# Two routed low-rank feed-forward layers around causal rotary attention

A Trainium2 kernel in raw Bass, and a series of changes to it. Each change is traced through the code, then its result is given.

The kernel applies a routed low-rank feed-forward layer to 2048 tokens in four chunks of 512, then causal attention over eight pairs of heads, then the feed-forward layer again. The tensor engine multiplies operands split into a high and a low float32r part. The scalar engine writes high parts, table functions and PSUM copies, the vector engine writes low parts, sums and masked products, and Pool takes rotary sine products, low parts and probability scaling. Eight PSUM banks are reused under the names `U` to `OUT1` in the feed-forward layer, and as score, transpose, value and output banks in attention. Every cross-engine order comes from hand-written semaphore counts, one increment per finished piece, and the first four rotary projections overlap the tail of the first feed-forward layer.

## The inputs

The reference program's inputs, by name, type and shape:

~~~text
L0_attn_x: float32 [2, 1024, 256]
L0_attn_wq: float32 [256, 16, 128]
L0_attn_wk: float32 [256, 16, 128]
L0_attn_wv: float32 [256, 16, 128]
L0_attn_wo: float32 [16, 128, 256]
L0_ffn_gate_w: float32 [8, 256]
L0_ffn_w_up: float32 [704, 256]
L0_ffn_w_gate: float32 [704, 256]
L0_ffn_w_down: float32 [256, 704]
L0_ffn_up_A: float32 [8, 16, 256]
L0_ffn_up_B: float32 [8, 704, 16]
L0_ffn_gate_A: float32 [8, 16, 256]
L0_ffn_gate_B: float32 [8, 704, 16]
L0_ffn_down_A: float32 [8, 16, 704]
L0_ffn_down_B: float32 [8, 256, 16]
~~~

## The kernel

This version passes the check below. Parts that the changes do not touch are left out, as marked.

~~~python
from contextlib import ExitStack
import numpy as np
import concourse.bass as bass
from concourse import mybir
ALU = mybir.AluOpType
ACT = mybir.ActivationFunctionType
AX = mybir.AxisListType
F32 = mybir.dt.float32
F32R = mybir.dt.float32r
BF16 = mybir.dt.bfloat16
U32 = mybir.dt.uint32
I32 = mybir.dt.int32
ds = bass.ds
P = 128
BATCH, SEQ, D = 2, 1024, 256
TOKENS = BATCH * SEQ
TILES = TOKENS // P
SEQ_TILES = SEQ // P
KT = D // P
CHUNK = 512
CHUNKS = TOKENS // CHUNK
CT = CHUNK // P
HEADS, HD = 16, 128
PAIRS = HEADS // 2
EXPERTS, RANK, HIDDEN = 8, 16, 704
ER = EXPERTS * RANK
FULL = HIDDEN // P
TAIL = HIDDEN - FULL * P
HT = FULL + 1
ALPHA = 2.0
EPS = 1e-5
SCALE = 1.0 / float(np.sqrt(np.float32(HD)))
MASKED = -1e30
HUGE = 3.0e38
OFF_ROUTE = 0
OFF_A = KT * EXPERTS
BLOCK0 = OFF_A + KT * 2 * ER
BLOCK = 1152
AT_UP, AT_GATE, AT_LORA_UP, AT_LORA_GATE, AT_DOWN_A, AT_DOWN = 0, 256, 512, 640, 768, 896
TAIL_LORA_UP, TAIL_LORA_GATE, TAIL_DOWN_A, TAIL_DOWN, TAIL_DOWN_B = 256, 384, 512, 640, 896
FFN_COLS = BLOCK0 + HT * BLOCK
SPLITS = 1 + HT
EARLY_SPLITS = 4
MASK_ROWS = 4 * EXPERTS
ROUTE_CHAIN, ROUTE_MAX, ROUTE_SHIFTED, ROUTE_SUMMED = 12, 6, 7, 8
EX_M1, EX_D, EX_C1, EX_C2 = range(4)
EX_COLS = 4 * P
UM_UP, UM_UP_STEP, UM_GATE, UM_GATE_STEP = range(4)
U, G, S0, S1, D1, D2, OUT0, OUT1 = range(8)
MASK_BANK, SPREAD_BANKS = S0, [S1, S0, S1, S0]
FIRST_MASK_BANK, FIRST_SPREAD_BANKS = D1, [D2, D1, D2, D1]
LN_BANKS = [(U, G), (S0, S1), (D1, D2), (OUT0, OUT1)]
LOGIT_BANKS = [U, G, D2, U]
TURNED_BANKS = [D1, D1, D1, OUT0]
T_BANK, PV_BANK = 4, 6
FIRST_PROJECTIONS = [U, S0, S1, G]
MISC_BANKS = [1, 3, 7, 3, 7, 7, 7, 7]
UNITS = 4
STEPS = UNITS * SEQ_TILES
T_LAG, PV_LAG, OUT_LAG = 2, 5, 8
ROPE_LAG = 2
PAIR_SPLITS_AT = {"o": 7, "v": 17, "k": 21, "q": 23}
DRAIN_STEPS = OUT_LAG + 1
EARLY_NORMS = 3
STATS_AT, STATS_STEP = [-11, -6, 6], [1, 1, 0]
NORM_AT, TURN_AT = [-1, 2, 7], [2, 3, 8]
DRAIN_SPLIT_AT, DRAIN_SPLITS = 3, EARLY_SPLITS
GROUPS_AT = [0, 1, 2, 3, 4, 6, 8, 10]
UNIT_GROUPS = 12
KINDS = ["v", "k", "q", "o"]
RAW_OF = {"k": 0, "q": 1, "v": 2, "o": 2}
# ... lines 72 to 79 left out
def build(nc, x_in, ffn_w, expand_w, attn_w, rope_w, out):
    with ExitStack() as ctx:
        def sem(name):
            return ctx.enter_context(nc.semaphore(name))
        def sbuf(stack, name, shape, dt=F32):
            return stack.enter_context(nc.sbuf_tensor(name, shape, dt))
# ... lines 86 to 96 left out
        ps = ctx.enter_context(nc.psum_tensor("ps", [P, 8, 512], F32))
# ... lines 98 to 245 left out
        def need(eng, semaphore, count):
            if not isinstance(count, int) or count > 0:
                eng.wait_ge(semaphore, count)
        def low(eng, dst, src, high):
            return eng.tensor_tensor(dst, src, high.bitcast(F32), ALU.subtract)
        def logitsT(c):
            return (up_act, hid)[c // 2][0:EXPERTS, c % 2, :]
        def rope_low_part(eng, index, u, k):
            eng.wait_ge(proj_high, index + 1)
            h, l = ((k_h, k_l), (q_h, q_l))[k % 2]
            cols = slice(512 * (k // 2), 512 * (k // 2) + 512)
            low(eng, l[u % 2][:, cols], rot[:, k % 2], h[u % 2][:, cols]).then_inc(proj_ready, 1)
# ... lines 258 to 270 left out
        def in_block(w, m, at, cols=P):
            at += BLOCK0 + BLOCK * m
            return w[:, at:at + cols]
# ... lines 274 to 279 left out
        def stage(g, m):
            return HT * g + m
# ... lines 282 to 330 left out
        def score_view(slot, i):
            n = P * (i + 1)
            if n <= 512:
                return ps[:, 2 * slot:2 * slot + 1, 0:n], 1, n
            return ps[:, 2 * slot:2 * slot + 2, 0:n // 2], 2, n // 2
# ... lines 336 to 382 left out
        def _(pool):
# ... lines 384 to 392 left out
            def layer_norm(n, k=0):
                pool.wait_ge(ln_var, n + 1)
                pool.tensor_tensor(rstd[:, k], var_eps[:, k], minus_half[:], ALU.pow).then_inc(ln_rstd, 1)
            def split_ffn(f, n):
                pool.wait_ge(w_high, SPLITS * f + n + 1)
                at = block_cols(n)
                low(pool, w_l[:, at], w_in[:, at], w_h[:, at]).then_inc(w_ready, 1)
# ... lines 400 to 432 left out
            def ffn(f):
                if f == 0:
                    for c in range(CHUNKS):
                        layer_norm(c, c % 2)
                        if c == CHUNKS - 2:
                            split_ffn(f, 0)
                else:
                    layer_norm(2 * CHUNKS + EARLY_NORMS, EARLY_NORMS % 2)
                    pool.wait_ge(y_added, 8 * PAIRS)
                pool.iota(expert_i[:], pattern=[[1, EXPERTS]], base=0, channel_multiplier=0).then_inc(route_whole, 1)
                if f == 0:
                    for n in range(1, EARLY_SPLITS):
                        split_ffn(f, n)
                router(f)
                for s in range(4):
                    um_low_part(CHUNKS * f, s)
                for c in range(CHUNKS):
                    ffn_chunk(f, c)
            def rope_sin(index, ch):
                pool.wait_ge(proj_swapped, index + 1)
                need(pool, proj_rot, index)
                pool.tensor_tensor(rot_sin[:], swapped[:], rope[:, 1, 512 * ch:512 * ch + 512], ALU.mult)\
                    .then_inc(proj_sin, 1)
            def attention(p, first, last):
                for t in range(STEPS + (DRAIN_STEPS if last else 0)):
                    q, s = tile_at(p, t - 1)
                    if s < STEPS and not (first and t == 0):
                        n = P * (s % SEQ_TILES + 1)
                        pool.wait_ge(inv_done, STEPS * q + s + 1)
                        pool.nop(nofuse=True)
                        pool.tensor_scalar(probs[s % 4][:, 0:n], probs[s % 4][:, 0:n], inv_sum[:, s % 4:s % 4 + 1], 1.0,
                                           ALU.mult, ALU.mult).then_inc(probs_ready, 1)
                    side = side_work(p, t, first, last)
                    if side and side[0] == "proj":
                        rope_sin(side[2], side[3] // 2)
                    turn = rotation_to_end(p, t, first, last)
                    if turn:
                        rope_low_part(pool, turn[2], turn[1], turn[3])
                    if last:
                        for c in range(EARLY_NORMS):
                            if t == STEPS + STATS_AT[c] + CT * STATS_STEP[c] + 1:
                                layer_norm(2 * CHUNKS + c, c % 2)
                        if 0 <= t - STEPS - DRAIN_SPLIT_AT - 1 < DRAIN_SPLITS:
                            split_ffn(1, t - STEPS - DRAIN_SPLIT_AT - 1)
            ffn(0)
            pool.wait_ge(rope_loaded, 16)
            rope_sin(0, 0)
            rope_low_part(pool, 0, 0, 0)
            rope_sin(1, 0)
            layer_norm(2 * CHUNKS - 1)
            rope_sin(2, 1)
            rope_sin(3, 1)
            attention(0, True, False)
            for p in range(1, PAIRS - 1):
                attention(p, False, False)
            attention(PAIRS - 1, False, True)
            ffn(1)
        @block.scalar
        def _(act):
            def split_ffn(f, n):
                act.wait_ge(w_loaded[n], 16 * (f + 1))
                at = block_cols(n)
                act.activation(w_h[:, at], w_in[:, at], ACT.Copy).then_inc(w_high, 1)
            def keep_logits(f, c):
                act.wait_ge(logitsT_done, 4 * f + c + 1)
                act.activation(logitsT(c), ps[0:EXPERTS, LOGIT_BANKS[c], :], ACT.Copy).then_inc(logitsT_kept, 1)
            def layer_norm_high(n, c, banks=(OUT0, OUT1)):
                for kt in range(KT):
# ... lines 501 to 503 left out
            def mask_high_part(g, bank):
                act.wait_ge(mask_turned, g + 1)
                act.activation(maskT_h[:], ps[:, bank, :], ACT.Copy).then_inc(mask_high, 1)
            def keep_spread(g, e, banks):
                act.wait_ge(spread_done, 4 * g + e + 1)
                act.activation(spread[:, g % 2, e], ps[:, banks[e], :], ACT.Copy).then_inc(spread_kept, 1)
            def um_high_part(g, s):
                act.wait_ge(um_raw, 4 * g + s + 1)
                act.activation(um_h[:, g % 2, s], part_sum[:, s % 2], ACT.Copy).then_inc(um_high, 1)
            def first_setup(g):
                mask_high_part(g, FIRST_MASK_BANK)
# ... lines 515 to 534 left out
            def mixed_high_part(g, m):
# ... lines 536 to 538 left out
                need(act, mixed_used, x)
                act.activation(mixed_h[0:rows], mixed[0:rows], ACT.Copy).then_inc(mixed_high, 1)
            def dm_high_part(g):
                act.wait_ge(dm_raw, g + 1)
                act.activation(dm_h[:], part_sum[:, 0], ACT.Copy).then_inc(dm_high, 1)
            def ffn_chunk(f, c):
                g = CHUNKS * f + c
                ahead = c < CHUNKS - 1
                for m in range(HT):
# ... lines 548 to 560 left out
                    else:
# ... lines 562 to 564 left out
                        if f == 0 and not ahead:
                            split_pair("q", 0)
                            act.wait_ge(mixed_used, stage(g, FULL))
                            swap_halves(0, FIRST_PROJECTIONS[0])
                        silu(g, m, 1)
# ... lines 570 to 576 left out
                        um_high_part(g + 1, UM_UP_STEP)
                    if c == 0 and EARLY_SPLITS + m < SPLITS:
                        split_ffn(f, EARLY_SPLITS + m)
                    hid_high_part(g, m, 1)
                    if c > 0 and m == 0:
                        dm_high_part(g - 1)
                    mixed_high_part(g, m)
                if not ahead and f == 0:
                    act.activation(table_scratch[:], minus_half[:, 0:1], ACT.Exp)
                    swap_halves(1, FIRST_PROJECTIONS[1])
                if not ahead:
                    dm_high_part(g)
            def ffn(f):
                if f == 0:
                    for c in range(CHUNKS):
                        layer_norm_high(c, c, LN_BANKS[c])
                        split_ffn(f, c)
                        if c > 0:
                            keep_logits(f, c - 1)
                else:
                    layer_norm_high(2 * CHUNKS + EARLY_NORMS - 1, EARLY_NORMS - 1, LN_BANKS[EARLY_NORMS - 1])
                    act.wait_ge(y_added, 8 * PAIRS)
                    for c in range(EARLY_NORMS):
                        keep_logits(f, c)
                    layer_norm_high(2 * CHUNKS + EARLY_NORMS, EARLY_NORMS, LN_BANKS[EARLY_NORMS])
                keep_logits(f, CHUNKS - 1)
                act.wait_ge(expand_loaded, 16 * (f + 1))
                act.activation(expand[:].rearrange("p a b -> p (a b)"), expand_raw[:], ACT.Copy).then_inc(expand_ready, 1)
                act.wait_ge(route_chain, ROUTE_CHAIN * f + ROUTE_SHIFTED)
                act.activation(route[:], route[:], ACT.Exp).then_inc(route_exp, 1)
                act.activation(table_scratch[:], minus_half[:, 0:1], ACT.Silu)
                first_setup(CHUNKS * f)
                for c in range(CHUNKS):
                    ffn_chunk(f, c)
            def split_pair(kind, p):
                act.wait_ge(wa_loaded[kind], 16 * (p + 1))
                if kind in "kq":
                    need(act, proj_done, 16 * p - (kind == "k"))
                elif kind == "v":
                    need(act, v_done, 8 * p)
                else:
                    need(act, y_done, 8 * p)
                act.activation(wa_h[kind][:].rearrange("p a b -> p (a b)"), w_raw[RAW_OF[kind]][:], ACT.Copy)\
                    .then_inc(wa_high[kind], 1)
            def swap_halves(index, bank):
                act.wait_ge(proj_cos, index + 1)
                need(act, proj_sin, index)
                act.activation(swapped[0:64], ps[64:128, bank, :], ACT.Copy)
                act.activation(swapped[64:128], ps[0:64, bank, :], ACT.Copy).then_inc(proj_swapped, 1)
            def rope_high(index, u, k):
                act.wait_ge(proj_rot, index + 1)
                h = (k_h, q_h)[k % 2]
                act.activation(h[u % 2][:, 512 * (k // 2):512 * (k // 2) + 512], rot[:, k % 2], ACT.Copy)\
                    .then_inc(proj_high, 1)
            def value_high(index, b, k, bank):
                act.wait_ge(v_done, index + 1)
                act.activation(v_h[:, b, 2 * k:2 * k + 2, :].rearrange("p a b -> p (a b)"), ps[:, bank, :],
                               ACT.Copy).then_inc(v_high, 1)
            def attention(p, first, last):
                for t in range(STEPS + (DRAIN_STEPS if last else 0)):
                    tile = tile_of_step(p, t, T_LAG + 1, first)
                    if tile:
# ... lines 639 to 641 left out
                        for n, (slot, count) in enumerate(tile_groups(i)):
                            act.wait_ge(turned, groups_before(q, s) + n + 1)
                            bank = T_BANK + (GROUPS_AT[i] + n) % 2
                            act.activation(pT_h[i // 2 % 2][:, slot:slot + count, half:half + P],
                                           ps[:, bank, 0:P * count].rearrange("p (a b) -> p a b", a=count),
                                           ACT.Copy).then_inc(pT_high, 1)
                    turn = rotation_to_end(p, t, first, last)
                    if turn:
                        rope_high(turn[2], turn[1], turn[3])
                    chunk = chunk_of_step(p, t, PV_LAG + 1, first)
                    if chunk:
                        u, c, index, _, _ = chunk
                        dst = oA_h[:, 256 * c:256 * c + 256] if u % 2 == 0 else oB_h[:, c % 2]
                        act.wait_ge(pv_done, index + 1)
                        act.activation(dst, ps[:, PV_BANK, 0:256], ACT.Copy).then_inc(o_high, 1)
                    side = side_work(p, t, first, last)
                    if side and side[0] == "v":
# ... lines 659 to 676 left out
                    if last:
                        for c in range(EARLY_NORMS):
                            if t == STEPS + TURN_AT[c] + 1:
                                layer_norm_high(2 * CHUNKS + c, c, LN_BANKS[c])
                        if 0 <= t - STEPS - DRAIN_SPLIT_AT < DRAIN_SPLITS:
                            if t == STEPS + DRAIN_SPLIT_AT:
                                act.wait_ge(scores_done, STEPS * PAIRS)
                            split_ffn(1, t - STEPS - DRAIN_SPLIT_AT)
            ffn(0)
            rope_high(0, 0, 0)
            rope_high(1, 0, 1)
            swap_halves(2, FIRST_PROJECTIONS[2])
            act.wait_ge(out_done, 2 * CHUNKS)
            split_pair("v", 0)
            swap_halves(3, FIRST_PROJECTIONS[3])
            attention(0, True, False)
            for p in range(1, PAIRS - 1):
                attention(p, False, False)
            attention(PAIRS - 1, False, True)
            ffn(1)
        @block.vector
        def _(dve):
            def layer_norm_stats(n, c, k=0):
                for tt in range(CT):
                    tile_stats(c, tt, k, tt == CT - 1)
                aggregate(n, k)
            def tile_stats(c, tt, k, is_last):
                ins = dve.bn_stats(stats[:, k, tt, :], x_sb[:, ds(CT * c + tt, 1), :].rearrange("p a d -> p (a d)"))
                if is_last:
                    ins.then_inc(ln_stats, 1)
            def aggregate(n, k):
# ... lines 708 to 712 left out
                dve.wait_ge(ln_aggr, n + 1)
                dve.tensor_scalar(var_eps[:, k], mean_var[:, k, :, 1], EPS, None, ALU.add).then_inc(ln_var, 1)
            def layer_norm(n, c, k=0, dst=xn, ahead=0, tiles=range(CT)):
                if tiles[0] == 0:
                    dve.wait_ge(ln_rstd, n + 1)
                    need(dve, xn_turned, KT * (n - ahead))
                for tt in tiles:
                    ins = dve.tensor_scalar(dst[:, tt, :], x_sb[:, ds(CT * c + tt, 1), :].rearrange("p a d -> p (a d)"),
                                            mean_var[:, k, tt, 0:1], rstd[:, k, tt:tt + 1], ALU.subtract, ALU.mult)
                if tiles[-1] == CT - 1:
                    ins.then_inc(xn_ready, 1)
# ... lines 724 to 781 left out
            def update_x(g, c, banks=(0, 1)):
                for k in banks:
                    dve.wait_ge(out_done, 2 * g + (k + 1))
                    tiles = x_sb[:, ds(CT * c + 2 * k, 2), :].rearrange("p a d -> p (a d)")
                    dve.scalar_tensor_tensor(out=tiles, in0=ps[:, OUT0 + k, :], scalar=0.5, in1=tiles,
                                             op0=ALU.mult, op1=ALU.add).then_inc(x_updated, 1)
# ... lines 788 to 793 left out
            def mask_low_rank(g, s):
                dve.wait_ge(low_rank, 2 * g + s // 2 + 1)
                dve.wait_ge(spread_kept, 4 * g + s % 2 + 1)
                need(dve, um_low, 4 * g + s - 1)
                dve.tensor_tensor(part_sum[:, s % 2], ps[:, S1 if s < UM_GATE else S0, :], spread[:, g % 2, s % 2],
                                  ALU.mult).then_inc(um_raw, 1)
            def weigh_gate(g, m, j):
                x = stage(g, m)
                need(dve, mixed_done, x)
                if m == 0:
                    dve.wait_ge(spread_kept, 4 * g + EX_C1 + j + 1)
                if m < FULL:
                    if m > 0:
                        dve.wait_ge(hid_low, 2 * FULL * g + 2 * m - 1 + j)
                    dve.wait_ge(gate_done, 2 * FULL * g + 2 * m + j + 1)
                    dve.tensor_tensor(hid[:, j], ps[:, G, :], spread[:, g % 2, EX_C1 + j], ALU.mult)\
                        .then_inc(gate_weighed, 1)
                else:
                    dve.wait_ge(hid_low, 2 * FULL * g + 2 * m - 1 + j)
                    dve.wait_ge(up_done, 2 * x + j + 1)
                    dve.tensor_tensor(hid[0:TAIL, j], ps[TAIL:2 * TAIL, G, :], spread[TAIL:2 * TAIL, g % 2, EX_C1 + j],
                                      ALU.mult).then_inc(gate_weighed, 1)
            def hidden(g, m, j):
                rows = P if m < FULL else TAIL
                x = stage(g, m)
                dve.wait_ge(gate_weighed, 2 * x + j + 1)
                dve.wait_ge(silu_done, 2 * x + j + 1)
                dve.tensor_tensor(hid[0:rows, j], up_act[0:rows, j], hid[0:rows, j], ALU.mult).then_inc(hid_done, 1)
            def mix(g, m):
                rows = P if m < FULL else TAIL
# ... lines 824 to 827 left out
                else:
                    need(dve, tail_low, 3 * g)
                dve.tensor_tensor(mixed[0:rows], hid[0:rows, 0], hid[0:rows, 1], ALU.add).then_inc(mixed_done, 1)
            def tail_hid_low(g, j):
                dve.wait_ge(hid_high, 2 * stage(g, FULL) + j + 1)
                low(dve, hid_h[TAIL:P, j], hid[0:TAIL, j], hid_h[0:TAIL, j]).then_inc(tail_low, 1)
            def tail_mixed_low(g):
                dve.wait_ge(mixed_high, stage(g, FULL) + 1)
                low(dve, mixed_h[TAIL:P], mixed[0:TAIL], mixed_h[0:TAIL]).then_inc(tail_low, 1)
            def dm_part(g, j):
                dve.wait_ge(hid_used, 2 * stage(g, FULL) + j + 1)
                if j == 0:
                    dve.tensor_tensor(part_sum[:, 0], ps[:, D1, :], spread[:, g % 2, EX_M1], ALU.mult).then_inc(dm_parts, 1)
                else:
                    dve.scalar_tensor_tensor(out=part_sum[:, 1], in0=spread[:, g % 2, EX_D], scalar=0.0, in1=ps[:, D2, :],
                                             op0=ALU.max, op1=ALU.mult).then_inc(dm_parts, 1)
            def dm_sum(g):
                dve.wait_ge(dm_parts, 2 * g + 2)
                dve.tensor_tensor(part_sum[:, 0], part_sum[:, 0], part_sum[:, 1], ALU.add).then_inc(dm_raw, 1)
            def dm_low_part(g):
                dve.wait_ge(dm_high, g + 1)
                low(dve, dm_l[:], part_sum[:, 0], dm_h[:]).then_inc(dm_low, 1)
            def first_setup(g):
                pad_mask(g, 0)
                mask_low_part(g, FIRST_MASK_BANK)
                for s in range(4):
                    mask_low_rank(g, s)
            def ffn_chunk(f, c):
                g = CHUNKS * f + c
                ahead = c < CHUNKS - 1
                norm = f == 0 and c > 0
                for m in range(HT):
                    if ahead and m == 0:
                        pad_mask(g + 1, c + 1)
                    if norm and m == 2:
                        dve.wait_ge(x_updated, 2 * g)
                        dve.nop(nofuse=True)
                        layer_norm_stats(CHUNKS + c - 1, c - 1)
# ... lines 866 to 874 left out
                    if c > 0 and m == 0:
                        dm_part(g - 1, 0)
                    if ahead and m == 1:
                        mask_low_part(g + 1, MASK_BANK)
                    if c > 0 and m == 1:
                        update_x(g - 1, c - 1)
                    if ahead and m == 3:
                        mask_low_rank(g + 1, UM_UP)
                        mask_low_rank(g + 1, UM_UP_STEP)
                    if m == FULL:
                        tail_hid_low(g, 0)
                    if m == FULL and f == 0 and not ahead:
                        for kind in "kq":
                            split_pair(kind, 0)
                        dve.wait_ge(rope_loaded, 16)
                        rope_cos(0, 0, FIRST_PROJECTIONS[0])
                    weigh_gate(g, m, 1)
                    hidden(g, m, 1)
                    if c > 0 and m == 0:
                        dm_part(g - 1, 1)
                        dm_sum(g - 1)
                    mix(g, m)
                    if c > 0 and m == 0:
                        dm_low_part(g - 1)
                    if m == FULL:
                        tail_hid_low(g, 1)
                        tail_mixed_low(g)
                if not ahead:
                    if f == 0:
                        rope_cos(1, 1, FIRST_PROJECTIONS[1])
                    for j in range(2):
                        dm_part(g, j)
                    dm_sum(g)
                    if f == 0:
                        rope_sum(0, 0)
                    dm_low_part(g)
                    if f == 0:
                        rope_sum(1, 1)
                        rope_cos(2, 2, FIRST_PROJECTIONS[2])
                    update_x(g, c)
            def ffn(f):
                if f == 0:
                    dve.memset(cm_pad[:], 0.0)
                    for c in range(CHUNKS + 1):
                        if c < CHUNKS:
                            dve.wait_ge(x_loaded[c], 16)
                            if c == 0:
                                dve.wait_ge(consts_made, 5)
                            layer_norm_stats(c, c, c % 2)
                        if c > 0:
                            layer_norm(c - 1, c - 1, (c - 1) % 2, xn_of(c - 1, 0), min(c - 1, 1))
                        if c > 1:
                            layer_norm_low(c - 2, c - 2, LN_BANKS[c - 2])
                else:
                    dve.wait_ge(y_added, 8 * PAIRS)
                    dve.nop(nofuse=True)
                    last = 2 * CHUNKS + EARLY_NORMS
                    layer_norm_stats(last, EARLY_NORMS, EARLY_NORMS % 2)
                    dve.memset(cm_pad[:], 0.0)
                    layer_norm_low(last - 1, EARLY_NORMS - 1, LN_BANKS[EARLY_NORMS - 1])
                    layer_norm(last, EARLY_NORMS, EARLY_NORMS % 2, xn_of(EARLY_NORMS, 1), 1)
                layer_norm_low(8 * f + CHUNKS - 1, CHUNKS - 1, LN_BANKS[CHUNKS - 1])
                router(f)
                first_setup(CHUNKS * f)
                for c in range(CHUNKS):
                    ffn_chunk(f, c)
            def split_pair(kind, p):
                dve.wait_ge(wa_high[kind], p + 1)
                low(dve, wa_l[kind][:].rearrange("p a b -> p (a b)"), w_raw[RAW_OF[kind]][:],
                    wa_h[kind][:].rearrange("p a b -> p (a b)")).then_inc(wa_ready[kind], 1)
            def rope_cos(index, k, bank):
                dve.wait_ge(proj_done, index + 1)
                need(dve, proj_ready, index - 1)
                dve.tensor_tensor(rot[:, k % 2], ps[:, bank, :], rope[:, 0, 512 * (k // 2):512 * (k // 2) + 512],
                                  ALU.mult).then_inc(proj_cos, 1)
            def rope_sum(index, k):
                dve.wait_ge(proj_cos, index + 1)
                dve.wait_ge(proj_sin, index + 1)
                dve.tensor_tensor(rot[:, k % 2], rot[:, k % 2], rot_sin[:], ALU.add).then_inc(proj_rot, 1)
            def value_low(index, b, k, bank):
                dve.wait_ge(v_high, index + 1)
# ... lines 956 to 982 left out
            def attention(p, first, last):
                for t in range(STEPS + (DRAIN_STEPS if last else 0)):
                    y = out_of_step(p, t, OUT_LAG + 1, first)
                    if y:
# ... lines 987 to 989 left out
                        need(dve, y_added, index - 3)
                        dve.tensor_tensor(tiles, ps[:, misc_bank(t - 1), :], tiles, ALU.add).then_inc(y_added, 1)
                    turn = rotation_to_end(p, t, first, last)
                    if turn:
# ... lines 994 to 996 left out
                    if t < STEPS:
                        view, a, n = score_view(t % 2, t % SEQ_TILES)
                        dve.wait_ge(scores_done, STEPS * p + t + 1)
                        dve.nop(nofuse=True)
                        dve.tensor_tensor_reduce(out=view, in0=view,
                                                 in1=causal[:, SEQ - a * n:].rearrange("p (a n) -> p a n", a=a),
                                                 scale=-SCALE, scalar=HUGE, op0=ALU.add, op1=ALU.min,
                                                 accum_out=neg_max[:, t % 4:t % 4 + 1]).then_inc(max_done, 1)
                    if first and t < 2:
                        rope_sum(2 + t, 2 + t)
                        rope_low_part(dve, 2 + t, 0, 2 + t)
                    if first and t == 0:
                        layer_norm_low(2 * CHUNKS - 1, CHUNKS - 1)
                    tile = tile_of_step(p, t, T_LAG + 1, first)
                    if tile:
                        q, s = tile
                        i = s % SEQ_TILES
                        half = P * (i % 2)
                        for n, (slot, count) in enumerate(tile_groups(i)):
                            dve.wait_ge(pT_high, groups_before(q, s) + n + 1)
                            bank = T_BANK + (GROUPS_AT[i] + n) % 2
                            low(dve, pT_l[i // 2 % 2][:, slot:slot + count, half:half + P],
                                ps[:, bank, 0:P * count].rearrange("p (a b) -> p a b", a=count),
                                pT_h[i // 2 % 2][:, slot:slot + count, half:half + P]).then_inc(pT_ready, 1)
                    side = side_work(p, t, first, last)
                    if side and side[0] == "proj":
# ... lines 1023 to 1026 left out
                    if chunk:
# ... lines 1028 to 1030 left out
                        dve.wait_ge(o_high, index + 1)
                        low(dve, l, ps[:, PV_BANK, 0:256], h).then_inc(o_ready, 1)
                    if t % 2 == 0:
                        invert_sum(p, t, first)
                    for kind, at in PAIR_SPLITS_AT.items():
                        if t == at + 1 and (kind == "o" or not last):
                            split_pair(kind, p + (kind != "o"))
                    if last:
                        for c in range(EARLY_NORMS):
                            norm_early(2 * CHUNKS + c, c, t - STEPS)
            ffn(0)
            rope_low_part(dve, 1, 0, 1)
            rope_cos(3, 3, FIRST_PROJECTIONS[3])
            layer_norm_stats(2 * CHUNKS - 1, CHUNKS - 1)
            split_pair("v", 0)
            layer_norm(2 * CHUNKS - 1, CHUNKS - 1, dst=xn_last)
            attention(0, True, False)
            for p in range(1, PAIRS - 1):
                attention(p, False, False)
            attention(PAIRS - 1, False, True)
            ffn(1)
        @block.tensor
        def _(pe):
            def product(dst, w, x, start, stop, skip=False):
                pe.matmul(dst, w[0], x[0], start=start, stop=False, skip_group_check=skip)
                pe.matmul(dst, w[0], x[1], start=False, stop=False, skip_group_check=skip)
                return pe.matmul(dst, w[1], x[0], start=False, stop=stop, skip_group_check=skip)
            def xnT(kt, cols):
                return xnT_h[:, kt, cols], xnT_l[:, kt, cols]
            def layer_norm(n, src=xn, banks=(OUT0, OUT1)):
                pe.wait_ge(xn_ready, n + 1)
                for kt in range(KT):
                    if banks == (OUT0, OUT1):
                        need(pe, xnT_ready, KT * n - (KT - 1) + kt)
                    for tt in range(CT):
                        ins = pe.transpose(ps[:, banks[kt], P * tt:P * tt + P], src[:, tt, P * kt:P * kt + P], ident[:])
                    ins.then_inc(xn_turned, 1)
# ... lines 1068 to 1085 left out
            bank_user = {}
            def bank_free(bank):
                if bank in bank_user:
                    kind, index = bank_user[bank]
                    pe.wait_ge({"proj": proj_swapped, "v": v_ready, "o": y_added}[kind], index + 1)
                elif bank == MISC_BANKS[-1]:
                    pe.wait_ge(xnT_ready, KT * 2 * CHUNKS)
# ... lines 1093 to 1113 left out
            def spread_out(g, e, banks):
                if e < EX_C1:
                    pe.matmul(ps[:, banks[e], :], expand[:, e], maskT_h[:], start=True, stop=True).then_inc(spread_done, 1)
                else:
                    pe.wait_ge(spread_kept, 4 * g + e - 1)
                    pe.matmul(ps[:, banks[e], :], expand[:, e], maskT_h[:], start=True, stop=False)
                    pe.matmul(ps[:, banks[e], :], expand[:, e], maskT_l[:], start=False, stop=True).then_inc(spread_done, 1)
            def base(bank, m, at, c):
                for kt in range(KT):
                    ins = product(ps[:, bank, :], (in_block(w_h, m, at + P * kt), in_block(w_l, m, at + P * kt)),
                                  xnT(kt, chunk_cols(c)), kt == 0, False, skip=True)
                return ins
            def lora(bank, g, m, at, s, stop=True):
                pe.wait_ge(um_low, 4 * g + s + 1)
                return product(ps[:, bank, :], (in_block(w_h, m, at), in_block(w_l, m, at)),
                               (um_h[:, g % 2, s], um_l[:, g % 2, s]), False, stop, skip=True)
            def down_a(g, m, j):
# ... lines 1131 to 1134 left out
                else:
                    pe.wait_ge(tail_low, 3 * g + j + 1)
                    pe.matmul(ps[:, D1 + j, :], in_block(w_h, m, TAIL_DOWN_A), hid_h[:, j], start=False, stop=False)
                    ins = pe.matmul(ps[:, D1 + j, :], in_block(w_l, m, TAIL_DOWN_A), hid_h[:, j], start=False, stop=True)
                ins.then_inc(hid_used, 1)
            def down(g, m):
                if m < FULL:
# ... lines 1142 to 1150 left out
                                      m == 0 and tt % 2 == 0, False, skip=True)
                    else:
                        for w in (w_h, w_l):
                            ins = pe.matmul(dst, mixed_h[:, tok], in_block(w, m, TAIL_DOWN, D), start=False, stop=False,
                                            skip_group_check=True)
                ins.then_inc(mixed_used, 1)
            def down_b(g):
                pe.wait_ge(dm_low, g + 1)
                for tt in range(CT):
                    cols = slice(P * tt, P * tt + P)
                    ins = product(ps[:, OUT0 + tt // 2, D * (tt % 2):D * (tt % 2) + D], (dm_h[:, cols], dm_l[:, cols]),
                                  (in_block(w_h, FULL, TAIL_DOWN_B, D), in_block(w_l, FULL, TAIL_DOWN_B, D)),
                                  False, True, skip=True)
                    if tt % 2 == 1:
                        ins.then_inc(out_done, 1)
            def slot_a(f, c, m):
                g = CHUNKS * f + c
                if c < CHUNKS - 1:
                    if m == 1:
# ... lines 1170 to 1254 left out
            def first_projection(k):
                if k < 2:
                    pe.wait_ge(wa_ready["kq"[k]], 1)
                project(k, 0, k, FIRST_PROJECTIONS[k])
            def ffn(f):
                if f == 0:
                    pe.wait_ge(consts_made, 5)
                if f == 0:
                    for c in range(CHUNKS):
                        layer_norm(c, xn_of(c, 0), LN_BANKS[c])
                        if c > 0:
                            router_logits(f, c - 1)
                else:
                    for c in range(EARLY_NORMS):
                        router_logits(f, c)
                    pe.wait_ge(y_added, 8 * PAIRS)
                    layer_norm(2 * CHUNKS + EARLY_NORMS, xn_of(EARLY_NORMS, 1), LN_BANKS[EARLY_NORMS])
                first = CHUNKS * f
                turn_logits(f, range(CHUNKS - 1))
                router_logits(f, CHUNKS - 1)
                low_rank_products(first, 0, 0)
                turn_logits(f, range(CHUNKS - 1, CHUNKS))
                low_rank_products(first, 0, 1)
                pe.wait_ge(w_ready, SPLITS * f + 2)
                base(U, 0, AT_UP, 0)
                base(G, 0, AT_GATE, 0)
                turn_mask(first, FIRST_MASK_BANK)
                pe.wait_ge(expand_ready, f + 1)
                pe.wait_ge(mask_high, first + 1)
                spread_out(first, EX_M1, FIRST_SPREAD_BANKS)
                pe.wait_ge(mask_low, first + 1)
                spread_out(first, EX_D, FIRST_SPREAD_BANKS)
                spread_out(first, EX_C1, FIRST_SPREAD_BANKS)
                spread_out(first, EX_C2, FIRST_SPREAD_BANKS)
                for c in range(CHUNKS):
                    ffn_chunk(f, c)
                last = first + CHUNKS - 1
                if f == 0:
                    pe.wait_ge(xnT_ready, KT * (2 * CHUNKS - 1))
                    first_projection(1)
                    first_projection(2)
                for j in range(2):
                    down_a(last, FULL, j)
                down(last, FULL)
                if f == 0:
                    first_projection(3)
                down_b(last)
            def values(index, b, k, bank):
                bank_free(bank)
                for half in range(2):
                    tok = SEQ * b + P * (2 * k + half)
                    for kt in range(KT):
                        ins = product(ps[:, bank, 256 * half:256 * half + 256], xnT(kt, slice(tok, tok + P)),
                                      (wa_h["v"][:, kt, :], wa_l["v"][:, kt, :]), kt == 0, kt == KT - 1)
                ins.then_inc(v_done, 1)
                bank_user[bank] = "v", index
            def side(p, t, first, last):
                work = side_work(p, t, first, last)
                if not work:
                    return
                kind, what, index, k = work
                if kind == "proj":
                    if t >= STEPS - SEQ_TILES and k < 2:
                        pe.wait_ge(wa_ready["kq"[k % 2]], p + 2)
                    project(index, what, k, misc_bank(t))
                else:
                    if first and t < SEQ_TILES and k == 0:
                        pe.wait_ge(wa_ready["v"], 1)
                    if t >= STEPS - SEQ_TILES and k == 0:
                        pe.wait_ge(wa_ready["v"], p + 2)
                    values(index, what, k, misc_bank(t))
            def scores(p, t, first):
                u, i = unit_of(t)
                view, a, n = score_view(t % 2, i)
                if not (first and t < 2):
                    pe.wait_ge(exp_done, STEPS * p + t - 1)
                if i in (4, 5):
                    bank_free(2 * (t % 2) + 1)
                if i % 4 == 0:
                    pe.wait_ge(proj_ready, 4 * (UNITS * p + u) + 2 + i // 2)
                for part_at in range(a):
                    dst = ps[:, 2 * (t % 2) + part_at, 0:n]
                    keys = slice(n * part_at, n * part_at + n)
                    rows = slice(P * i, P * i + P)
                    ins = product(dst, (q_h[u % 2][:, rows], q_l[u % 2][:, rows]),
                                  (k_h[u % 2][:, keys], k_l[u % 2][:, keys]), True, True)
                ins.then_inc(scores_done, 1)
            def turn(q, s):
                i = s % SEQ_TILES
                pe.wait_ge(probs_ready, STEPS * q + s + 1)
                for n, (slot, count) in enumerate(tile_groups(i)):
                    need(pe, pT_ready, groups_before(q, s) + n - 1)
                    bank = T_BANK + (GROUPS_AT[i] + n) % 2
                    for k in range(count):
                        kt = 2 * (i // 2) + 1 - (slot + k)
                        ins = pe.transpose(ps[:, bank, P * k:P * k + P], probs[s % 4][:, P * kt:P * kt + P], ident[:])
                    ins.then_inc(turned, 1)
            def weigh(u, c, index, q, s, first_unit):
                pe.wait_ge(pT_ready, groups_through(q, s))
                need(pe, o_ready, index)
# ... lines 1355 to 1376 left out
                             tuple(v[:, c % 2, P * half:P * half + P] for v in (oB_h, oB_l)))
                        ins = product(ps[:, bank, 256 * half:256 * half + 256], o,
                                      (wa_h["o"][:, head, :], wa_l["o"][:, head, :]), head == 0, head == 1)
                ins.then_inc(y_done, 1)
                bank_user[bank] = "o", index
            def attention(p, first, last):
                if not first:
                    bank_user.update({1: ("proj", 16 * p), 3: ("v", 8 * p + 1), 7: ("v", 8 * p + 3)})
                for t in range(STEPS + (DRAIN_STEPS if last else 0)):
                    if t < STEPS:
                        scores(p, t, first)
                    side(p, t, first, last)
                    if first and t == 0:
                        layer_norm(2 * CHUNKS - 1, xn_last)
                    chunk = chunk_of_step(p, t, PV_LAG, first)
                    if chunk:
                        weigh(*chunk, first and chunk[0] == 0)
                    y = out_of_step(p, t, OUT_LAG, first)
                    if y:
                        project_out(*y, misc_bank(t))
                    tile = tile_of_step(p, t, T_LAG, first)
                    if tile:
                        turn(*tile)
                    for c in range(EARLY_NORMS if last else 0):
                        if t == STEPS + TURN_AT[c]:
                            if c == 0:
                                pe.wait_ge(exp_done, STEPS * PAIRS)
                            if c == 2:
                                pe.wait_ge(pT_ready, UNITS * UNIT_GROUPS * PAIRS)
                            layer_norm(2 * CHUNKS + c, xn_of(c, 1), LN_BANKS[c])
# ... lines 1407 to 1460 left out
def kernel(**inputs):
# ... lines 1462 to 1474 left out
    args = [nc.dram_tensor(n, a.shape, mybir.dt.from_np(a.dtype), kind="ExternalInput").ap() for n, a in arrays.items()]
    out = nc.dram_tensor("out", (TOKENS, D), F32, kind="ExternalOutput").ap()
# ... lines 1477 to 1480 left out
~~~

## The check

Each version is built for the chip and then run in the instruction-level simulator with its race detector on. The run must end, and the outputs must be finite and agree with the reference within bounds. A version can fail by a data race (a PSUM bank conflict among them), a semaphore race, a deadlock, NaN or inf, wrong values, a read of memory that it has not written, or a refusal by the build. The simulator fills memory that was never written with NaN and refuses most reads of bytes that still belong to an earlier tile.

## Change 1, to the kernel above

~~~diff
--- before.py
+++ after.py
@@ -53,7 +53,7 @@
 LOGIT_BANKS = [U, G, D2, U]
 TURNED_BANKS = [D1, D1, D1, OUT0]
 T_BANK, PV_BANK = 4, 6
-FIRST_PROJECTIONS = [U, S0, S1, G]
+FIRST_PROJECTIONS = [U, S1, S0, D1]
 MISC_BANKS = [1, 3, 7, 3, 7, 7, 7, 7]
 UNITS = 4
 STEPS = UNITS * SEQ_TILES
@@ -476,12 +476,10 @@
                             split_ffn(1, t - STEPS - DRAIN_SPLIT_AT - 1)
             ffn(0)
             pool.wait_ge(rope_loaded, 16)
-            rope_sin(0, 0)
-            rope_low_part(pool, 0, 0, 0)
-            rope_sin(1, 0)
-            layer_norm(2 * CHUNKS - 1)
-            rope_sin(2, 1)
-            rope_sin(3, 1)
+            for k in range(4):
+                rope_sin(k, k // 2)
+                if k == 2:
+                    layer_norm(2 * CHUNKS - 1)
             attention(0, True, False)
             for p in range(1, PAIRS - 1):
                 attention(p, False, False)
@@ -583,6 +581,7 @@
                     mixed_high_part(g, m)
                 if not ahead and f == 0:
                     act.activation(table_scratch[:], minus_half[:, 0:1], ACT.Exp)
+                    rope_high(0, 0, 0)
                     swap_halves(1, FIRST_PROJECTIONS[1])
                 if not ahead:
                     dm_high_part(g)
@@ -683,7 +682,6 @@
                                 act.wait_ge(scores_done, STEPS * PAIRS)
                             split_ffn(1, t - STEPS - DRAIN_SPLIT_AT)
             ffn(0)
-            rope_high(0, 0, 0)
             rope_high(1, 0, 1)
             swap_halves(2, FIRST_PROJECTIONS[2])
             act.wait_ge(out_done, 2 * CHUNKS)
@@ -881,11 +879,12 @@
                     if ahead and m == 3:
                         mask_low_rank(g + 1, UM_UP)
                         mask_low_rank(g + 1, UM_UP_STEP)
+                    if m == FULL and f == 0 and not ahead:
+                        split_pair("k", 0)
                     if m == FULL:
                         tail_hid_low(g, 0)
                     if m == FULL and f == 0 and not ahead:
-                        for kind in "kq":
-                            split_pair(kind, 0)
+                        split_pair("q", 0)
                         dve.wait_ge(rope_loaded, 16)
                         rope_cos(0, 0, FIRST_PROJECTIONS[0])
                     weigh_gate(g, m, 1)
@@ -901,16 +900,19 @@
                         tail_mixed_low(g)
                 if not ahead:
                     if f == 0:
+                        rope_sum(0, 0)
                         rope_cos(1, 1, FIRST_PROJECTIONS[1])
                     for j in range(2):
                         dm_part(g, j)
                     dm_sum(g)
                     if f == 0:
-                        rope_sum(0, 0)
+                        rope_low_part(dve, 0, 0, 0)
                     dm_low_part(g)
                     if f == 0:
+                        rope_cos(2, 2, FIRST_PROJECTIONS[2])
                         rope_sum(1, 1)
-                        rope_cos(2, 2, FIRST_PROJECTIONS[2])
+                        rope_low_part(dve, 1, 0, 1)
+                        rope_cos(3, 3, FIRST_PROJECTIONS[3])
                     update_x(g, c)
             def ffn(f):
                 if f == 0:
@@ -1003,7 +1005,8 @@
                                                  scale=-SCALE, scalar=HUGE, op0=ALU.add, op1=ALU.min,
                                                  accum_out=neg_max[:, t % 4:t % 4 + 1]).then_inc(max_done, 1)
                     if first and t < 2:
-                        rope_sum(2 + t, 2 + t)
+                        if t == 1:
+                            rope_sum(3, 3)
                         rope_low_part(dve, 2 + t, 0, 2 + t)
                     if first and t == 0:
                         layer_norm_low(2 * CHUNKS - 1, CHUNKS - 1)
@@ -1039,10 +1042,11 @@
                         for c in range(EARLY_NORMS):
                             norm_early(2 * CHUNKS + c, c, t - STEPS)
             ffn(0)
-            rope_low_part(dve, 1, 0, 1)
-            rope_cos(3, 3, FIRST_PROJECTIONS[3])
+            split_pair("v", 0)
+            rope_sum(2, 2)
+            dve.wait_ge(x_updated, 2 * CHUNKS)
+            dve.nop(nofuse=True)
             layer_norm_stats(2 * CHUNKS - 1, CHUNKS - 1)
-            split_pair("v", 0)
             layer_norm(2 * CHUNKS - 1, CHUNKS - 1, dst=xn_last)
             attention(0, True, False)
             for p in range(1, PAIRS - 1):
@@ -1297,6 +1301,7 @@
                     down_a(last, FULL, j)
                 down(last, FULL)
                 if f == 0:
+                    pe.wait_ge(dm_parts, 2 * last + 1)
                     first_projection(3)
                 down_b(last)
             def values(index, b, k, bank):
@@ -1328,6 +1333,8 @@
                 view, a, n = score_view(t % 2, i)
                 if not (first and t < 2):
                     pe.wait_ge(exp_done, STEPS * p + t - 1)
+                elif t == 1:
+                    bank_free(FIRST_PROJECTIONS[2])
                 if i in (4, 5):
                     bank_free(2 * (t % 2) + 1)
                 if i % 4 == 0:
@@ -1342,6 +1349,8 @@
             def turn(q, s):
                 i = s % SEQ_TILES
                 pe.wait_ge(probs_ready, STEPS * q + s + 1)
+                if q == 0 and s == 0:
+                    bank_free(FIRST_PROJECTIONS[3])
                 for n, (slot, count) in enumerate(tile_groups(i)):
                     need(pe, pT_ready, groups_before(q, s) + n - 1)
                     bank = T_BANK + (GROUPS_AT[i] + n) % 2
@@ -1383,11 +1392,14 @@
                 if not first:
                     bank_user.update({1: ("proj", 16 * p), 3: ("v", 8 * p + 1), 7: ("v", 8 * p + 3)})
                 for t in range(STEPS + (DRAIN_STEPS if last else 0)):
-                    if t < STEPS:
+                    if first and t == 0:
+                        side(p, t, first, last)
                         scores(p, t, first)
-                    side(p, t, first, last)
-                    if first and t == 0:
                         layer_norm(2 * CHUNKS - 1, xn_last)
+                    else:
+                        if t < STEPS:
+                            scores(p, t, first)
+                        side(p, t, first, last)
                     chunk = chunk_of_step(p, t, PV_LAG, first)
                     if chunk:
                         weigh(*chunk, first and chunk[0] == 0)
~~~

The change moves three first projections to other banks, reorders the first rotation steps, shifts two low parts, and adds PE waits. Two things are to be checked: whether bank `D1` is written by `first_projection(3)` and the first `turn` only after its earlier readers finish, and whether the reordered `rope_sum`, `rope_high`, `rope_sin` and `layer_norm` waits form no cycle across the engines.

`dm_part(3, 0)` reads `ps[:, D1, :]`, with `last` equal to 3. Chunks 0 to 2 give six `dm_parts` increments and this read the seventh, and `pe.wait_ge(dm_parts, 2 * last + 1)` asks for 7 before `first_projection(3)` writes bank 4. That projection's readers are `rope_cos(3, 3, ...)` and `swap_halves(3, ...)`, the latter behind `proj_cos` 4. Pool's `rope_sin(3, 1)` awaits `proj_swapped` 4. The Trainium skill ("TensorE: Matmul & The Clock Gate") gives Pool a strict FIFO per core, so the `probs_ready` 1 that the first `turn` awaits follows both reads. At `t == 1` the scores write bank 2, `S0`, now projection 2's, behind `bank_free(FIRST_PROJECTIONS[2])`, which asks for `proj_swapped` 3.

`rope_sum(0, 0)` needs `proj_sin` 1, and `rope_high(0, 0, 0)` its `proj_rot` 1. `swap_halves(1, ...)` needs `proj_cos` 2, raised before `dm_sum`. `rope_sum(1, 1)` gets `proj_sin` 2. `rope_cos(3, ...)` needs projection 3, whose `dm_parts` 7 was raised earlier on the vector queue. `rope_sum(2, 2)` needs `proj_sin` 3 from `rope_sin(2, 1)`, which precedes Pool's `layer_norm`. That awaits `ln_var` 8, raised after `rope_sum(2, 2)`. `rope_sin(3, 1)` then finds `proj_rot` 3. Every wait points to work already released, so no cycle forms.

Verdict: it passes the check.

Result: the version passed the check.

## Change 2, on top of change 1

~~~diff
--- before.py
+++ after.py
@@ -20,6 +20,7 @@
 CHUNK = 512
 CHUNKS = TOKENS // CHUNK
 CT = CHUNK // P
+HALF = CHUNK // 2
 HEADS, HD = 16, 128
 PAIRS = HEADS // 2
 EXPERTS, RANK, HIDDEN = 8, 16, 704
@@ -583,8 +584,13 @@
                     act.activation(table_scratch[:], minus_half[:, 0:1], ACT.Exp)
                     rope_high(0, 0, 0)
                     swap_halves(1, FIRST_PROJECTIONS[1])
-                if not ahead:
+                if not ahead and f == 0:
                     dm_high_part(g)
+                if not ahead and f == 1:
+                    for half in range(2):
+                        cols = slice(HALF * half, HALF * half + HALF)
+                        act.wait_ge(dm_raw, g + half + 1)
+                        act.activation(dm_h[:, cols], part_sum[:, 0, cols], ACT.Copy).then_inc(dm_high, 1)
             def ffn(f):
                 if f == 0:
                     for c in range(CHUNKS):
@@ -842,6 +848,23 @@
             def dm_sum(g):
                 dve.wait_ge(dm_parts, 2 * g + 2)
                 dve.tensor_tensor(part_sum[:, 0], part_sum[:, 0], part_sum[:, 1], ALU.add).then_inc(dm_raw, 1)
+            def half_cols(half):
+                return slice(HALF * half, HALF * half + HALF)
+            def dm_half_part(g, half):
+                cols = half_cols(half)
+                if half == 0:
+                    dve.wait_ge(hid_used, 2 * stage(g, FULL) + 2)
+                dve.scalar_tensor_tensor(out=part_sum[:, 1, cols], in0=spread[:, g % 2, EX_D, cols], scalar=0.0,
+                                         in1=ps[:, D2, cols], op0=ALU.max, op1=ALU.mult).then_inc(dm_parts, 1)
+            def dm_half_sum(g, half):
+                cols = half_cols(half)
+                dve.wait_ge(dm_parts, 2 * g + 2 + half)
+                dve.tensor_tensor(part_sum[:, 0, cols], part_sum[:, 0, cols], part_sum[:, 1, cols], ALU.add)\
+                    .then_inc(dm_raw, 1)
+            def dm_half_low(g, half):
+                cols = half_cols(half)
+                dve.wait_ge(dm_high, g + half + 1)
+                low(dve, dm_l[:, cols], part_sum[:, 0, cols], dm_h[:, cols]).then_inc(dm_low, 1)
             def dm_low_part(g):
                 dve.wait_ge(dm_high, g + 1)
                 low(dve, dm_l[:], part_sum[:, 0], dm_h[:]).then_inc(dm_low, 1)
@@ -898,7 +921,16 @@
                     if m == FULL:
                         tail_hid_low(g, 1)
                         tail_mixed_low(g)
-                if not ahead:
+                if not ahead and f == 1:
+                    dm_part(g, 0)
+                    dm_half_part(g, 0)
+                    dm_half_sum(g, 0)
+                    dm_half_part(g, 1)
+                    dm_half_low(g, 0)
+                    dm_half_sum(g, 1)
+                    dm_half_low(g, 1)
+                    update_x(g, c)
+                if not ahead and f == 0:
                     if f == 0:
                         rope_sum(0, 0)
                         rope_cos(1, 1, FIRST_PROJECTIONS[1])
@@ -1161,6 +1193,8 @@
             def down_b(g):
                 pe.wait_ge(dm_low, g + 1)
                 for tt in range(CT):
+                    if tt == CT // 2 and g == 2 * CHUNKS - 1:
+                        pe.wait_ge(dm_low, g + 2)
                     cols = slice(P * tt, P * tt + P)
                     ins = product(ps[:, OUT0 + tt // 2, D * (tt % 2):D * (tt % 2) + D], (dm_h[:, cols], dm_l[:, cols]),
                                   (in_block(w_h, FULL, TAIL_DOWN_B, D), in_block(w_l, FULL, TAIL_DOWN_B, D)),
~~~

The change splits the last chunk's `dm` sum, high part and low part into two column halves when `f == 1`. Two things are to be checked: whether the `dm_parts`, `dm_raw`, `dm_high` and `dm_low` counts each prove the half that their waiter reads, and whether `down_b` reads columns of `dm_h` and `dm_l` only after both engines have written them.

In the last chunk `g` is 7, and chunks 0 to 6 leave `dm_parts` at 14 and the other three counts at 7. `dm_part(7, 0)` makes 15, and the two `dm_half_part` calls make 16 and 17. `dm_half_sum` waits `2 * g + 2 + half`, which is 16 and then 17. Its increments bring `dm_raw` to 8 and 9. The scalar engine waits `g + half + 1`, the same 8 and 9, and raises `dm_high` to 8 and 9 for `dm_half_low`. While it reads one half of `part_sum[:, 0]`, the vector engine writes only `part_sum[:, 1]` or the other half. Each count stands for its half.

`down_b(7)` waits `dm_low` 8; with `CT` 4, steps 0 and 1 read columns 0 to 255. At `tt == CT // 2` it waits `g + 2`, 9, and reads 256 to 511. Each `dm_half_low` had waited for `dm_high` of the same columns, so both buffers are written. The reads of `down_b(6)` ended earlier: `update_x(6, 2)`, ahead on the vector queue, waited `out_done` 14.

Verdict: it passes the check.

Result: the version passed the check.

## Change 3, on top of change 2

~~~diff
--- before.py
+++ after.py
@@ -54,7 +54,7 @@
 LOGIT_BANKS = [U, G, D2, U]
 TURNED_BANKS = [D1, D1, D1, OUT0]
 T_BANK, PV_BANK = 4, 6
-FIRST_PROJECTIONS = [U, S1, S0, D1]
+FIRST_PROJECTIONS = [U, S0, S1, G]
 MISC_BANKS = [1, 3, 7, 3, 7, 7, 7, 7]
 UNITS = 4
 STEPS = UNITS * SEQ_TILES
@@ -477,10 +477,12 @@
                             split_ffn(1, t - STEPS - DRAIN_SPLIT_AT - 1)
             ffn(0)
             pool.wait_ge(rope_loaded, 16)
-            for k in range(4):
-                rope_sin(k, k // 2)
-                if k == 2:
-                    layer_norm(2 * CHUNKS - 1)
+            rope_sin(0, 0)
+            rope_low_part(pool, 0, 0, 0)
+            rope_sin(1, 0)
+            layer_norm(2 * CHUNKS - 1)
+            rope_sin(2, 1)
+            rope_sin(3, 1)
             attention(0, True, False)
             for p in range(1, PAIRS - 1):
                 attention(p, False, False)
~~~

The change restores the earlier `FIRST_PROJECTIONS` banks and the earlier pool sequence, including `rope_low_part(pool, 0, 0, 0)` and `layer_norm` ahead of `rope_sin(2, 1)`. Two things are to be checked: whether pool's wait on `ln_var` and the vector engine's `rope_sum(2, 2)` wait on `proj_sin` can both be met, and whether `proj_ready` rises exactly once per rotated projection.

Pool issues `rope_sin(0, 0)` and `rope_sin(1, 0)`, bringing `proj_sin` to 2, and then `layer_norm(2 * CHUNKS - 1)`, which waits `ln_var` 8. The vector engine raises that count in `layer_norm_stats(2 * CHUNKS - 1, ...)`, behind `rope_sum(2, 2)`, which waits `proj_sin` 3. The third increment belongs to `rope_sin(2, 1)`, behind Pool's `layer_norm`. The two waits close a circle.

A break comes earlier, at projection 0's low part. The vector engine still issues `rope_low_part(dve, 0, 0, 0)` after `dm_sum(g)`, and Pool now issues `rope_low_part(pool, 0, 0, 0)` too. Both wait only `proj_high` 1, which the single `rope_high(0, 0, 0)` raises, both write `k_l[0][:, 0:512]`, and both increment `proj_ready`. The vector engine's knowledge of Pool at that point is `proj_sin` 1 from `rope_sum(0, 0)`, which covers `rope_sin(0, 0)` but not the instruction behind it. The two writes are therefore unordered, a data race, and `proj_ready` counts one projection twice. Both stand ahead of the circle's waits on their queues, so the race is met first.

Verdict: it fails with a data race.

Result: the version failed with a data race.

~~~text
RaceCondition: Single-core race (core 0)
WRITE(qk0_3) without proper synchronization with prior op WRITE(qk0_3) which is Pool instruction #107, but this WRITE is only synchronized with Pool instructions through #106.
Prior Instruction I-333 :  PL TensorTensor wait:S[proj_high]>=1 out=[dt.float32r@qk0_3_set:[[1024, 128], [1, 512]]] in=[dt.float32@rot_set:[[1024, 128], [1, 512]], dt.float32@qk0_2_set:[[1024, 128], [1, 512]]] op=AluOpType.subtract  update:S[proj_ready]++1
Current Instruction I-6466 : DVE TensorTensor wait:S[proj_high]>=1 out=[dt.float32r@qk0_3_set:[[1024, 128], [1, 512]]] in=[dt.float32@rot_set:[[1024, 128], [1, 512]], dt.float32@qk0_2_set:[[1024, 128], [1, 512]]] op=AluOpType.subtract  update:S[proj_ready]++1
~~~

## Change 4, on top of change 1

~~~diff
--- before.py
+++ after.py
@@ -1005,8 +1005,7 @@
                                                  scale=-SCALE, scalar=HUGE, op0=ALU.add, op1=ALU.min,
                                                  accum_out=neg_max[:, t % 4:t % 4 + 1]).then_inc(max_done, 1)
                     if first and t < 2:
-                        if t == 1:
-                            rope_sum(3, 3)
+                        rope_sum(2 + t, 2 + t)
                         rope_low_part(dve, 2 + t, 0, 2 + t)
                     if first and t == 0:
                         layer_norm_low(2 * CHUNKS - 1, CHUNKS - 1)
~~~

The change makes the vector engine call `rope_sum(2 + t, 2 + t)` at both of the first two attention steps instead of only the second. Two things are to be checked: whether `rot[:, 0]` receives projection 2's `rot_sin` exactly once, and whether each `proj_rot` count still proves the one sum that `rope_high` and `rope_sin` wait for.

After `ffn(0)` the vector engine already runs `rope_sum(2, 2)`, which adds `rot_sin` to `rot[:, 0]`. At `t == 0` the new line runs `rope_sum(2 + t, 2 + t)`, again with index 2 and the same `rot[:, 0]`. Projection 2 thus receives a sine term twice, which makes its rotated values wrong.

The increments of `proj_rot` become 1 and 2 for projections 0 and 1, 3 after `ffn(0)`, 4 for the repeat, and 5 for projection 3, so count 4 no longer means projection 3's sum. Count 3 already lets Pool run `rope_sin(3, 1)`, whose `need(pool, proj_rot, index)` asks for 3, and it overwrites `rot_sin`. The repeat waits `proj_cos` 3 and `proj_sin` 3, both met before, and reads `rot_sin`. Through `layer_norm`'s `ln_rstd` 8 the vector engine knows that Pool finished its own `layer_norm`, but `rope_sin(3, 1)` comes after that. `scores_done` 1 rests on `proj_ready` 2, projections 0 and 1. So this read races with Pool's write of `rot_sin`, at the repeat itself, before any output could be compared.

Verdict: it fails with a data race.

Result: the version failed with a data race.

~~~text
RaceCondition: Single-core race (core 0)
READ(rot_sin) without proper synchronization with prior op WRITE(rot_sin) which is Pool instruction #110, but this READ is only synchronized with Pool instructions through #109.
Prior Instruction I-342 :  PL TensorTensor wait:S[proj_rot]>=3 out=[dt.float32@rot_sin_set:[[512, 128], [1, 512]]] in=[dt.float32@swapped_set:[[512, 128], [1, 512]], dt.float32@rope_set+1536:[[2048, 128], [1, 512]]] op=AluOpType.mult  update:S[proj_sin]++1
Current Instruction I-6510 : DVE TensorTensor wait:S[proj_sin]>=3 out=[dt.float32@rot_set:[[1024, 128], [1, 512]]] in=[dt.float32@rot_set:[[1024, 128], [1, 512]], dt.float32@rot_sin_set:[[512, 128], [1, 512]]] op=AluOpType.add  update:S[proj_rot]++1
~~~

## Change 5, on top of change 2

~~~diff
--- before.py
+++ after.py
@@ -907,7 +907,8 @@
                     if m == FULL:
                         tail_hid_low(g, 0)
                     if m == FULL and f == 0 and not ahead:
-                        split_pair("q", 0)
+                        for kind in "kq":
+                            split_pair(kind, 0)
                         dve.wait_ge(rope_loaded, 16)
                         rope_cos(0, 0, FIRST_PROJECTIONS[0])
                     weigh_gate(g, m, 1)
@@ -921,18 +922,8 @@
                     if m == FULL:
                         tail_hid_low(g, 1)
                         tail_mixed_low(g)
-                if not ahead and f == 1:
-                    dm_part(g, 0)
-                    dm_half_part(g, 0)
-                    dm_half_sum(g, 0)
-                    dm_half_part(g, 1)
-                    dm_half_low(g, 0)
-                    dm_half_sum(g, 1)
-                    dm_half_low(g, 1)
-                    update_x(g, c)
-                if not ahead and f == 0:
+                if not ahead:
                     if f == 0:
-                        rope_sum(0, 0)
                         rope_cos(1, 1, FIRST_PROJECTIONS[1])
                     for j in range(2):
                         dm_part(g, j)
~~~

The change puts `split_pair` for both kinds after `tail_hid_low(g, 0)`, drops the vector engine's half-column `dm` path, and drops `rope_sum(0, 0)` from the last chunk. Two things are to be checked: whether `proj_rot` still reaches the count that `rope_high(0, 0, 0)` awaits, and whether `dm_raw` and `dm_low` still reach `g + 2` for their waiters when `f == 1`.

With `rope_sum(0, 0)` gone, the next `proj_rot` increment is `rope_sum(1, 1)`. It stands behind `rope_low_part(dve, 0, 0, 0)`, which waits `proj_high` 1 from `rope_high(0, 0, 0)`, which waits `proj_rot` 1: a circle at the end of chunk 3. In the second layer `dm_sum(7)` and `dm_low_part(7)` raise `dm_raw` and `dm_low` from 7 to 8, while the scalar engine's second half and `down_b` wait for 9. Both places are broken.

Both come after an earlier fault at `m == FULL` of the first layer's last chunk. `split_pair("k", 0)` still stands before `tail_hid_low(g, 0)`, and the loop `for kind in "kq":` calls it again. The first call raises `wa_ready["k"]` to 1, which is the weight count that `first_projection` awaits before projection 0 reads `wa_l["k"]`. The second call waits `wa_high["k"]` 1, met already, and rewrites `wa_l["k"]`. Between the calls stands only the `hid_high` wait, which does not count projection 0. The wait on `proj_done` 1 is in `rope_cos(0, ...)`, behind the rewrite. The write therefore races with the tensor engine's read.

Verdict: it fails with a data race.

Result: the version failed with a data race.

~~~text
RaceCondition: Single-core race (core 0)
WRITE(wk_l) without proper synchronization with prior op READ(wk_l) which is PE instruction #1173, but this WRITE is only synchronized with PE instructions through #1155.
Prior Instruction I-12162 :  PE Matmult out=[dt.float32@ps_set:[[4096, 128], [1, 512]]] in=[dt.float32r@xnT_h_set:[[4096, 128], [1, 512]], dt.float32r@wk_l_set:[[512, 128], [1, 128]]] start_tensor_calc=False stop_tensor_calc=False tile_size=(128, 128) tile_position=(0, 0) 
Current Instruction I-6434 : DVE TensorTensor wait:S[wk_high]>=1 out=[dt.float32r@wk_l_set:[[512, 128], [1, 512]]] in=[dt.float32@w_raw0_set:[[512, 128], [1, 512]], dt.float32@wk_h_set:[[512, 128], [1, 512]]] op=AluOpType.subtract  update:S[wk_ready]++1
~~~

## Change 6, to the kernel above

~~~diff
--- before.py
+++ after.py
@@ -1039,10 +1039,11 @@
                         for c in range(EARLY_NORMS):
                             norm_early(2 * CHUNKS + c, c, t - STEPS)
             ffn(0)
-            rope_low_part(dve, 1, 0, 1)
-            rope_cos(3, 3, FIRST_PROJECTIONS[3])
+            split_pair("v", 0)
+            rope_sum(2, 2)
+            dve.wait_ge(x_updated, 2 * CHUNKS)
+            dve.nop(nofuse=True)
             layer_norm_stats(2 * CHUNKS - 1, CHUNKS - 1)
-            split_pair("v", 0)
             layer_norm(2 * CHUNKS - 1, CHUNKS - 1, dst=xn_last)
             attention(0, True, False)
             for p in range(1, PAIRS - 1):
~~~

The change replaces `rope_low_part(dve, 1, 0, 1)` and `rope_cos(3, ...)` after `ffn(0)` with `rope_sum(2, 2)` and an `x_updated` wait, and moves `split_pair("v", 0)` earlier. Two things are to be checked: whether pool can reach `rope_sin(2, 1)` while `rope_sum(2, 2)` awaits `proj_sin`, and whether `proj_ready` and `proj_cos` still reach every count awaited.

Pool's order after `ffn(0)` is `rope_sin(0, 0)`, `rope_low_part(pool, 0, 0, 0)`, `rope_sin(1, 0)`, `layer_norm(2 * CHUNKS - 1)`, `rope_sin(2, 1)`. The first two sines bring `proj_sin` to 2. `layer_norm` then waits `ln_var` 8; the statistics for norms 0 to 6 have raised 7. The eighth comes from `layer_norm_stats(2 * CHUNKS - 1, ...)` on the vector engine, now behind `rope_sum(2, 2)`. That sum waits `proj_sin` 3, and the third increment is `rope_sin(2, 1)`, behind Pool's `layer_norm`. Pool waits for the vector engine and the vector engine for Pool, so neither moves.

The other counts fall short too. `rope_cos(0, ...)` to `rope_cos(2, ...)` leave `proj_cos` at 3, and with `rope_cos(3, ...)` gone the scalar engine's `swap_halves(3, ...)` stays at its wait for 4. `proj_ready` stands at 1 from Pool, since projection 1's low part is gone. `scores` waits for 2, and the next low part follows a `scores_done` 1 wait on the vector engine, itself parked in the circle. All four engines stop: a deadlock.

Verdict: it deadlocks.

Result: the version deadlocked.

~~~text
DeadlockException: Deadlock detected!
simulate(): machine quiescent with 25 timeline(s) still parked — deadlock:
  core 0 I-12222: parked on DeviceAcquire { device: Engine { engine: PE, component: WAIT_STAGE }, role: OTHER, parts: DeviceParts { mask: 65535, mode: 0 } }
  core 0 I-12222: parked on SemWait { wait: SyncWait { sync_type: semaphore, id: 178, ant_name: Some("proj_ready"), wait_mode: sem_ge_imm, wait_value: Some(2), wait_reg: None }, receive_overhead_ns: 29 }
  core 0 I-12223: parked on DeviceAcquire { device: Engine { engine: PE, component: WAIT_STAGE }, role: OTHER, parts: DeviceParts { mask: 65535, mode: 0 } }
  core 0 I-12224: parked on DeviceAcquire { device: Engine { engine: PE, component: WAIT_STAGE }, role: OTHER, parts: DeviceParts { mask: 65535, mode: 0 } }
[cut]
~~~

## Change 7, to the kernel above

~~~diff
--- before.py
+++ after.py
@@ -1297,6 +1297,7 @@
                     down_a(last, FULL, j)
                 down(last, FULL)
                 if f == 0:
+                    pe.wait_ge(dm_parts, 2 * last + 1)
                     first_projection(3)
                 down_b(last)
             def values(index, b, k, bank):
@@ -1328,6 +1329,8 @@
                 view, a, n = score_view(t % 2, i)
                 if not (first and t < 2):
                     pe.wait_ge(exp_done, STEPS * p + t - 1)
+                elif t == 1:
+                    bank_free(FIRST_PROJECTIONS[2])
                 if i in (4, 5):
                     bank_free(2 * (t % 2) + 1)
                 if i % 4 == 0:
~~~

The change adds a tensor-engine wait on `dm_parts` before `first_projection(3)` and a `bank_free(FIRST_PROJECTIONS[2])` call in `scores` at the first `t == 1`. Two things are to be checked: whether `dm_part(last, 0)` can run without any tensor-engine work issued behind the new wait, and whether the count awaited by `bank_free` is reached without the scores of that step.

The new wait asks for `dm_parts` 7, with `last` 3: two increments from each of chunks 0 to 2, then `dm_part(3, 0)`. That call waits `hid_used` `2 * stage(3, FULL) + 1`, raised by `down_a(last, FULL, 0)`, which the tensor engine issues before the wait. Just ahead of it on the vector engine stands `rope_cos(1, 1, ...)`, which waits `proj_done` 2; `first_projection(1)` and `first_projection(2)` also precede the wait. Behind the wait come projection 3, `down_b(last)` and attention, none of which these counts need. The wait is met.

At `t == 1`, `FIRST_PROJECTIONS[2]` is `S1`, bank 3. `bank_free` maps a "proj" user to `proj_swapped` at `index + 1`, which is 3 for projection 2. `swap_halves(2, ...)` raises it before the scalar engine enters attention, needing `proj_cos` 3 and `proj_sin` 2. The first comes from `rope_cos(2, 2, ...)` inside `ffn(0)`, the second from `rope_sin(1, 0)`, which Pool issues ahead of its `layer_norm`. That sine needs `proj_swapped` 2 and `proj_rot` 1, both raised without any score. The count arrives, so the step proceeds.

Verdict: it passes the check.

Result: the version passed the check.
